# A change to a kernel

A Trainium2 kernel in raw Bass. Each change is traced through the code before it is run; then its result is given, and at the end why.

## The inputs

From the reference program:

~~~python
kernel_name = 'mk_flamingo_gated_d1_seqx_r4_33f162'
~~~

The reference program's inputs, by name, type and shape:

~~~text
x: float32 [4, 512, 512]
ctx_1024: float32 [4, 512, 256]
g_xattn: float32 [1]
g_ffn: float32 [1]
L0_xattn_in_proj_w: float32 [512, 256]
L0_xattn_conv_w: float32 [512, 4]
L0_xattn_conv_b: float32 [512]
L0_xattn_x_proj_w: float32 [48, 512]
L0_xattn_dt_proj_w: float32 [512, 16]
L0_xattn_dt_proj_b: float32 [512]
L0_xattn_A_log: float32 [512, 16]
L0_xattn_D: float32 [512]
L0_ffn_w1: float32 [2048, 512]
L0_ffn_g1: float32 [512]
L0_ffn_w2: float32 [2048, 512]
L0_ffn_g2: float32 [512]
L0_ffn_w3: float32 [512, 2048]
L0_ffn_g3: float32 [2048]
~~~

## The kernel

This version passes the check below. Parts that the changes do not touch are left out, as marked.

~~~python
from contextlib import ExitStack
import numpy as np
import concourse.bass as bass
from concourse import mybir
F32 = mybir.dt.float32
BF16 = mybir.dt.bfloat16
F16 = mybir.dt.float16
F8 = mybir.dt.float8e4
ALU = mybir.AluOpType
ACT = mybir.ActivationFunctionType
AX = mybir.AxisListType
P = 128
B, L, D = 4, 512, 512
DM, NS, DR, DC = 256, 16, 16, 4
H = 2048
ET = D // P
Q = 4
NH = NS // 4
KQ = B * ET
LAG_A, LAG_B, LAG_C, LAG_D, LAG_E = 4, 5, 6, 7, 8
FIRST = KQ - LAG_C
NB = 5
XB = 3
WCH = 12
MAGIC = float(1.5 * 2**23)
OFFSET16 = 1536.0
QMAGIC = MAGIC + float(np.float16(OFFSET16).view(np.uint16))
TERN_AT = 9
ARTANH_HALF = 0.5493061443340549
LN_EPS, RMS_EPS = 1e-5, 1e-8
def ring_order():
    jobs = [("winT", 0), ("winT", 1), ("xprojT", 0), ("dtwT", 0), ("ctxT", 0, 0), ("ctxT", 0, 1)]
    jobs += [("inproj", 0, e) for e in range(ET)] + [("xproj", 0), ("dt", 0), ("ctxT", 1, 0), ("ctxT", 1, 1)]
    for k in range(KQ):
        b, et = divmod(k, ET)
        nxt = b + 1 < B
        ftb, ftc, ftd = k - LAG_B, k - LAG_C, k - LAG_D
        for q in range(Q):
            s = Q * k + q
            if q == 0:
                if nxt:
                    jobs.append(("inproj", b + 1, et))
                if ftc >= 0:
                    jobs += [(m, ftc, c) for c in (2, 3) for m in ("gate", "up")]
            if q == 1 and ftd >= 0:
                jobs += [("hT", ftd, 0), ("hT", ftd, 1)]
            if q == 2:
                if k + 1 < KQ:
                    jobs.append(("dt", k + 1))
                if k >= 1:
                    jobs.append(("yzT", k - 1))
                if ftb >= 0:
                    jobs.append(("aT", ftb))
            if TERN_AT < s <= TERN_AT + WCH:
                jobs += [("wT", s - TERN_AT - 1, i) for i in range(4)]
            if q == 0 and nxt and et == ET - 1:
                jobs.append(("xproj", b + 1))
            if q == 2 and ftb >= 0:
                jobs += [(m, ftb, c) for c in (0, 1) for m in ("gate", "up")]
            if q == 3:
                if ftd >= 0:
                    jobs.append(("down", ftd))
                if et == ET - 1 and b + 2 < B:
                    jobs += [("ctxT", b + 2, 0), ("ctxT", b + 2, 1)]
            if s == TERN_AT - 1:
                jobs.append(("wsum", 0))
    for ft in range(FIRST, KQ + 1):
        if ft < KQ:
            jobs += [(m, ft, c) for c in (2, 3) for m in ("gate", "up")]
        jobs += [("hT", ft - 1, 0), ("hT", ft - 1, 1)]
        if ft == FIRST:
            jobs.append(("yzT", KQ - 1))
        if ft + 1 < KQ:
            jobs.append(("aT", ft + 1))
            jobs += [(m, ft + 1, c) for c in (0, 1) for m in ("gate", "up")]
        jobs.append(("down", ft - 1))
    return jobs
ORDER = ring_order()
RING = {job: n for n, job in enumerate(ORDER)}
def abs_chunks(s):
    if s >= 8:
        return []
    k, q = divmod(s, Q)
    return {0: [6 * k], 1: [6 * k + 1], 2: [6 * k + 2, 6 * k + 3], 3: [6 * k + 4, 6 * k + 5]}[q]
def flamingo_block(nc, x, ctx_in, g_xattn, g_ffn, in_proj_w, conv_w, conv_b, x_proj_w, dt_proj_w, dt_proj_b,
                   A_log, D_skip, w1, g1, w2, g2, w3, g3, out):
    scratch = nc.dram_tensor("bc_scratch", [B, 2 * NS, L], F32).ap()
    with ExitStack() as ctx:
        def sb(name, shape, dt=F32):
            return ctx.enter_context(nc.sbuf_tensor(name, shape, dt))
        def psum(name, shape, dt=F32):
            return ctx.enter_context(nc.psum_tensor(name, shape, dt))
        def sem(name):
            return ctx.enter_context(nc.semaphore(name))
# ... lines 95 to 126 left out
        xdbl = sb("xdbl", [DR + 2 * NS, L])
        delta = sb("delta", [P, 2, L])
        du = sb("du", [P, 2, L])
        skip = sb("skip", [P, 2, L])
        b_rep = sb("b_rep", [P, 2, NH, L])
        c_rep = sb("c_rep", [P, NH, L])
# ... lines 133 to 148 left out
        deq = sb("deq", [P, 2, 2])
        a12T = sb("a12T", [P, 2, ET, P], BF16)
        h = sb("h", [P, 2, H])
        h_ss = sb("h_ss", [P, 3])
# ... lines 153 to 189 left out
        sp_corr = sem("sp_corr")
        sp_log1p = sem("sp_log1p")
        delta_done = sem("delta_done")
        act_seq = sem("act_seq")
        du_done = sem("du_done")
# ... lines 195 to 216 left out
        aT_done = sem("aT_done")
# ... lines 218 to 236 left out
        def bank(job):
            return ring[RING[job] % NB]
        def filled(eng, job):
            eng.wait_ge(full[RING[job] % NB], RING[job] // NB + 1)
        def freed_by(job):
            kind, i = job[0], job[1]
            c = job[2] if len(job) > 2 else 0
            return {
                "winT": (win_done, i + 1), "xprojT": (win_done, 3), "dtwT": (win_done, 4),
                "ctxT": (ctxT_done, 2 * i + c + 1), "inproj": (conv_done, ET * i + c + 1),
                "xproj": (xdbl_done, i + 1), "dt": (sp_relu, i + 1), "yzT": (x1_done, i + 1),
                "aT": (aT_done, i + 1), "gate": (silu_done, 4 * i + c + 1), "up": (h_done, 4 * i + c + 1),
                "hT": (hT_act if c else hT_dve, i + 1), "down": (o_done, i + 1),
                "wsum": (w_mean, 1), "wT": (wT_done, 4 * i + c + 1),
            }[kind]
        def bank16(job):
            return bank(job)[:, :].bitcast(F16)
        def low_half(words):
            return words.bitcast(F16).rearrange("p (d half) -> p d half", half=2)[:, :, 0]
        def chunk_src(c):
            m, r = divmod(c, 4)
            if m < 2:
                w = (w1, w2)[m]
                return w[512 * r:512 * (r + 1), :].rearrange("(t p) d -> p t d", p=P)
            return w3[P * r:P * (r + 1), :].rearrange("p (t d) -> p t d", d=512)
        def chunk_buf(j):
            return h[:, j % 2, :].rearrange("p (t d) -> p t d", t=4)
        def chunk_ld(j):
            return ld_w[j % 2], 16 * (j // 2 + 1)
        def wT_dst(c, i):
            m, r = divmod(c, 4)
            if m < 2:
                return (w1T, w2T)[m][:, i, 512 * r:512 * (r + 1)]
            return w3T[:, 4 * i:4 * i + 4, P * r:P * (r + 1)]
        def wT_src(c, i):
            part = bank(("wT", c, i))[:, :]
            return part if c < 8 else part.rearrange("p (a d) -> p a d", a=4)
        block = ctx.enter_context(nc.Block())
        @block.sync
        def _(sp):
# ... lines 277 to 292 left out
            def load_b(b):
                sp.wait_ge(xdbl_done, b + 1)
                sp.dma_start(scratch[b], xdbl[DR:DR + 2 * NS, :]).then_inc(sc_out, 16)
                sp.wait_ge(sc_out, 16 * (b + 1))
                if b >= 2:
                    sp.wait_ge(dbu_done, 16 * (b - 1))
                for lo in range(4):
                    sp.dma_start(b_rep[32 * lo:32 * lo + 32, b % 2, :, :],
                                 scratch[b, NH * lo:NH * (lo + 1), :].partition_broadcast(32))\
                      .then_inc(ld_b[b % 2], 16)
            def load_c(b):
                if b >= 1:
                    sp.wait_ge(hc_done, 16 * b)
                for lo in range(4):
                    sp.dma_start(c_rep[32 * lo:32 * lo + 32, :, :],
                                 scratch[b, NS + NH * lo:NS + NH * (lo + 1), :].partition_broadcast(32))\
                      .then_inc(ld_c, 16)
            def load_x1(b):
                if b >= XB:
                    sp.wait_ge(st_out[b % XB], 16 * ET * (b // XB))
                sp.dma_start(x1[:, b % XB, :, :], x[b].rearrange("(t p) d -> p t d", p=P)).then_inc(ld_x1[b % XB], 16)
            def load_xt(k):
                b, et = divmod(k, ET)
                if k >= 2:
                    sp.wait_ge(yz_done, k - 1)
                sp.dma_start(xt[:, k % 2, :], x[b, P * et:P * (et + 1), :]).then_inc(ld_xt[k % 2], 16)
            def load_chunk(j):
                if 2 <= j < WCH + 2:
                    sp.wait_ge(w_abs, j - 1)
                if j >= WCH + 2:
                    filled(sp, ("wT", j - WCH - 2, 3))
                sp.dma_start(chunk_buf(j), chunk_src(j % WCH)).then_inc(chunk_ld(j)[0], 16)
            def store_out(ft):
                b, t = divmod(ft, ET)
                sp.wait_ge(o_done, ft + 1)
                sp.dma_start(out[b, P * t:P * (t + 1), :], x1[:, b % XB, t, :]).then_inc(st_out[b % XB], 16)
# ... lines 329 to 339 left out
            for k in range(KQ):
                b, et = divmod(k, ET)
                if et == 0 and b + 2 < B:
                    sp.wait_ge(ctxT_done, 2 * (b + 2))
                    sp.dma_start(ctx_nat[:, :, :], ctx_in[b + 2].rearrange("(t p) d -> p t d", p=P))\
                      .then_inc(ld_ctx, 16)
                for q in range(Q):
                    s = Q * k + q
                    if q == 1 and k >= LAG_E:
                        store_out(k - LAG_E)
                    if q == 2 and 1 <= k and k + 1 < KQ:
                        load_xt(k + 1)
                    for c in abs_chunks(s):
                        load_chunk(c + 2)
                    if TERN_AT < s < TERN_AT + WCH - 1:
                        load_chunk(s - TERN_AT + WCH + 1)
                    if et == ET - 1 and b + 1 < B:
                        if q == 1:
                            load_b(b + 1)
                        if q == 2:
                            load_x1(b + 1)
                if et == ET - 1 and b + 1 < B:
                    load_c(b + 1)
            for ft in range(KQ - LAG_E, KQ):
# ... lines 364 to 368 left out
        def _(pool):
            g = nc.gpsimd
            n = [0]
            def link(ins):
                n[0] += 1
                ins.then_inc(pool_seq, 1)
                pool.wait_ge(pool_seq, n[0])
# ... lines 376 to 393 left out
            g.memset(minus_magic[:, :], -MAGIC).then_inc(masks, 1)
            def mul_du(k):
                pool.wait_ge(sp_log1p, k + 1)
                g.tensor_tensor(delta[:, k % 2, :], delta[:, k % 2, :], skip[:, k % 2, :], ALU.add)\
                 .then_inc(delta_done, 1)
                pool.wait_ge(delta_done, k + 1)
                pool.wait_ge(u_done, ET * (k // ET + 1))
                if k >= 2:
                    pool.wait_ge(du_bc, Q * (k - 1))
                g.tensor_tensor(du[:, k % 2, :], delta[:, k % 2, :], u[:, k % ET, :], ALU.mult).then_inc(du_done, 1)
            def mul_gains(ft):
                pool.wait_ge(xn_done, ft + 1)
                if ft == 0:
                    pool.wait_ge(ld_g, 16 * 3)
                g.tensor_tensor(a12[:, 0, :], a12[:, 1, :], g1b[:, :], ALU.mult).then_inc(a_mul, 1)
                pool.wait_ge(a_mul, 2 * ft + 1)
                g.tensor_tensor(a12[:, 1, :], a12[:, 1, :], g2b[:, :], ALU.mult).then_inc(a_mul, 1)
            def gated_y(k):
                pool.wait_ge(y_done, k + 1)
                pool.wait_ge(z_done, k + 1)
                g.tensor_tensor(yz[:, :], yz[:, :], xt[:, k % 2, :], ALU.mult).then_inc(yz_done, 1)
            def h_gain(ft, i):
                half = slice(H // 2 * i, H // 2 * (i + 1))
                pool.wait_ge(hss_done, 2 * ft + i + 1)
                g.tensor_tensor(h[:, ft % 2, half], h[:, ft % 2, half], g3b[:, half], ALU.mult).then_inc(h_mul, 1)
            def hidden_rstd(ft):
                pool.wait_ge(h_ms, ft + 1)
                g.tensor_tensor(h_sc[:, 1:2], h_sc[:, 0:1], half_neg[:, :], ALU.pow).then_inc(h_rstd, 1)
            def row_rstd(ft):
                pool.wait_ge(fvar, ft + 1)
                g.tensor_tensor(fsc[:, 1:2], fsc[:, 0:1], half_neg[:, :], ALU.pow).then_inc(frstd, 1)
            mul_du(0)
            for k in range(KQ):
                b, et = divmod(k, ET)
                fta, ftb, ftc = k - LAG_A, k - LAG_B, k - LAG_C
                for q in range(Q):
                    s = Q * k + q
                    if q == 1 and k >= 1:
                        gated_y(k - 1)
                    if q in (1, 2) and ftc >= 0:
                        h_gain(ftc, q - 1)
                    if q == 3:
                        if fta >= 0:
                            row_rstd(fta)
                        if ftc >= 0:
                            hidden_rstd(ftc)
                        if k + 1 < KQ:
                            mul_du(k + 1)
                    pool.wait_ge(scan_done, s + 1)
                    if s % 16 == 0:
# ... lines 444 to 446 left out
                    if q == 0:
                        pool.wait_ge(zvar, k + 1)
                        g.tensor_tensor(zsc[:, 1:2], zsc[:, 0:1], half_neg[:, :], ALU.pow).then_inc(zrstd, 1)
                        if ftb >= 0:
                            mul_gains(ftb)
            gated_y(KQ - 1)
            mul_gains(FIRST + 1)
            h_gain(FIRST, 0)
            for ft in range(FIRST, KQ):
                h_gain(ft, 1)
                hidden_rstd(ft)
                if ft == FIRST:
                    row_rstd(ft + 2)
                if ft + 2 < KQ:
# ... lines 461 to 466 left out
        def _(act):
            a = nc.scalar
            n = [0]
            EXP_LN = "natural_log_exp_and_others"
# ... lines 471 to 473 left out
            def copy_out(job, dst, src, done):
                filled(act, job)
                a.activation(dst, src, ACT.Copy).then_inc(done, 1)
            for i in range(2):
                copy_out(("winT", i), w_inT[:, i, :], bank(("winT", i))[:, :], win_done)
# ... lines 479 to 481 left out
            def ctx_evac(b):
                for i in range(2):
                    copy_out(("ctxT", b, i), ctxT[:, i, :], bank(("ctxT", b, i))[:, :], ctxT_done)
            def tap(b, et):
                job, m = ("inproj", b, et), ET * b + et
                filled(act, job)
                if m == 0:
                    act.wait_ge(ld_small, 64)
                if b >= 1:
                    act.wait_ge(du_done, m - ET + 1)
                    act.wait_ge(skip_done, m - ET + 1)
                a.activation(u[:, et, :], bank(job)[:, :], ACT.Identity, bias=convb_col[:, et:et + 1],
                             scale=conv_col[:, et, DC - 1:DC]).then_inc(tap_done, 1)
            def silu_u(b, et):
                act.wait_ge(conv_done, ET * b + et + 1)
                a.activation(u[:, et, :], u[:, et, :], ACT.Silu).then_inc(u_done, 1)
            def xproj_evac(b):
                job = ("xproj", b)
                filled(act, job)
                if b >= 1:
                    act.wait_ge(sc_out, 16 * b)
                a.activation(xdbl[:, :], bank(job)[0:DR + 2 * NS, :], ACT.Copy).then_inc(xdbl_done, 1)
            def a_link(ins):
                n[0] += 1
                ins.then_inc(act_seq, 1)
                act.wait_ge(act_seq, n[0])
            def softplus(k):
                et, kk = k % ET, k % 2
                job = ("dt", k)
                if k >= 2:
                    act.wait_ge(du_bc, Q * (k - 1))
                    act.wait_ge(du_done, k - 1)
                    act.wait_ge(y_done, k - 1)
                filled(act, job)
                bias = dtb_col[:, et:et + 1]
                a.activation(delta[:, kk, :], bank(job)[:, :], ACT.Abs, bias=bias).then_inc(act_seq, 1)
                n[0] += 1
                a.activation(skip[:, kk, :], bank(job)[:, :], ACT.Relu, bias=bias).then_inc(sp_relu, 1)
                act.wait_ge(act_seq, n[0])
                a_link(a.activation(delta[:, kk, :], delta[:, kk, :], ACT.Exp, scale=-1.0))
                a.activation(du[:, kk, :], delta[:, kk, :], ACT.Copy, bias=1.0).then_inc(sp_w, 1)
                act.wait_ge(sp_w, k + 1)
                if k >= 1:
                    act.wait_ge(sp_log1p, k)
                ftc = k - 1 - LAG_C
                if ftc >= 0:
                    act.wait_ge(hss_done, 2 * (ftc + 1))
                a.activation(work[:, :], du[:, kk, :], ACT.Ln).then_inc(sp_log, 1)
            def skip_mul(k):
                et = k % ET
                act.wait_ge(delta_done, k + 1)
                a.activation(skip[:, k % 2, :], u[:, et, :], ACT.Copy, scale=d_col[:, et:et + 1]).then_inc(skip_done, 1)
            def exps(s):
                act.wait_ge(dl_bc, s + 1)
                if s == 0:
                    act.wait_ge(a_done, 2)
                    act.wait_ge(masks, 7)
                if s >= 2:
                    act.wait_ge(scan_done, s - 1)
                for i in range(NH):
                    ins = a.activation(dA[:, s % 2, i, 1:L], dl_ps[:, 1:L], ACT.Exp,
                                       scale=a_neg[:, s % 16, i:i + 1])
                ins.then_inc(exp_done, 1)
            def gate_silu(ft, c):
                job = ("gate", ft, c)
                filled(act, job)
                act.wait_ge(deq_done, ft + 1)
                a.activation(h[:, ft % 2, 512 * c:512 * c + 512], bank(job)[:, :], ACT.Silu,
                             scale=deq[:, ft % 2, 0:1]).then_inc(silu_done, 1)
            def normalise(ft):
                act.wait_ge(fbias, ft + 1)
                if ft >= 1:
                    filled(act, ("aT", ft - 1))
                a.activation(a12[:, 1, :], x1[:, (ft // ET) % XB, ft % ET, :], ACT.Identity,
                             bias=fsc[:, 2:3], scale=fsc[:, 1:2]).then_inc(xn_done, 1)
            def quant(ft):
                act.wait_ge(a_scale, ft + 1)
                for i in range(2):
                    a.activation(a12[:, i, :], a12[:, i, :], ACT.Copy, bias=QMAGIC,
                                 scale=aq[:, i:i + 1]).then_inc(a_quant, 1)
            ctx_evac(0)
            act.wait_ge(ld_alog, 64)
            a.activation(a_neg[:, :, :], a_neg[:, :, :], ACT.Exp).then_inc(a_done, 1)
            for et in range(ET):
                tap(0, et)
            for et in range(ET):
                silu_u(0, et)
            a.preload_act_table_set(EXP_LN)
            xproj_evac(0)
            softplus(0)
            exps(0)
            ctx_evac(1)
            def quant_hidden(ft):
                act.wait_ge(h_scale, ft + 1)
                a.activation(h[:, ft % 2, :], h[:, ft % 2, :], ACT.Copy, bias=QMAGIC, scale=h_sc[:, 4:5])\
                 .then_inc(h_quant, 1)
            def square_sum(ft, i):
                act.wait_ge(h_done, 4 * ft + 2 * (i + 1))
                act.wait_ge(sp_log1p, min(ft + LAG_C + 1, KQ))
                if ft >= 1:
                    act.wait_ge(h_ms, ft)
                if 2 * ft + i > 0:
                    act.wait_ge(hss_done, 2 * ft + i)
                a.activation(squares, h[:, ft % 2, H // 2 * i:H // 2 * (i + 1)], ACT.Square,
                             accum_out=h_ss[:, i:i + 1]).then_inc(hss_done, 1)
            def evac_hT(ft):
                job = ("hT", ft, 1)
                filled(act, job)
                a.activation(hT[:, 8:16, :].rearrange("p a b -> p (a b)"), bank16(job), ACT.Copy, bias=-OFFSET16)\
                 .then_inc(hT_act, 1)
            for k in range(KQ):
                b, et = divmod(k, ET)
                fta, ftb, ftc, ftd = k - LAG_A, k - LAG_B, k - LAG_C, k - LAG_D
                nxt = b + 1 < B
                silu_late = ftc < 0 and et < ET - 1
                for q in range(Q):
                    s = Q * k + q
                    if q == 0:
                        if ftb >= 0:
                            normalise(ftb)
                        skip_mul(k)
                        if nxt:
                            tap(b + 1, et)
                    if q == 1:
                        if nxt and not silu_late:
                            silu_u(b + 1, et)
                        if ftc >= 0:
                            gate_silu(ftc, 2)
                            gate_silu(ftc, 3)
                        if not silu_late:
                            a.preload_act_table_set(EXP_LN)
                    if q == 3:
                        if silu_late:
                            silu_u(b + 1, et)
                        act.wait_ge(zbias, k + 1)
                        a.activation(xt[:, k % 2, :], xt[:, k % 2, :], ACT.Silu, bias=zsc[:, 2:3],
                                     scale=zsc[:, 1:2]).then_inc(z_done, 1)
                        if ftb >= 0:
                            gate_silu(ftb, 0)
                            gate_silu(ftb, 1)
                        if k + 1 < KQ:
                            a.preload_act_table_set(EXP_LN)
                    if s + 1 < Q * KQ:
                        exps(s + 1)
                    if q == 0:
                        if ftd >= 0:
                            quant_hidden(ftd)
                        if ftc >= 0:
                            square_sum(ftc, 0)
                    if q == 1:
                        if ftc >= 0:
                            square_sum(ftc, 1)
                        if ftd >= 0:
                            evac_hT(ftd)
                        if nxt and et == ET - 1:
                            xproj_evac(b + 1)
                        if ftb >= 0:
                            quant(ftb)
                    if q == 2 and k + 1 < KQ:
                        softplus(k + 1)
                    if TERN_AT < s <= TERN_AT + WCH:
                        c = s - TERN_AT - 1
                        for i in range(4):
                            filled(act, ("wT", c, i))
                            a.activation(wT_dst(c, i), wT_src(c, i), ACT.Sign, bias=minus_magic[:, :], saturate=False)\
                             .then_inc(wT_done, 1)
                    if q == 3 and et == ET - 1 and b + 2 < B:
                        ctx_evac(b + 2)
                    for c in abs_chunks(s):
                        act.wait_ge(*chunk_ld(c))
                        a.activation(chunk_buf(c), chunk_buf(c), ACT.Abs, accum_out=wsum[:, c:c + 1])\
                         .then_inc(w_abs, 1)
                    if s == TERN_AT - 1:
                        act.wait_ge(w_scale, 1)
                        a.activation(at[:, 6, :], at[:, 5, :], ACT.Ln).then_inc(at_ln, 1)
            normalise(FIRST + 1)
            quant_hidden(FIRST - 1)
            square_sum(FIRST, 0)
            for ft in range(FIRST, KQ + 1):
                if ft < KQ:
                    gate_silu(ft, 2)
                    gate_silu(ft, 3)
                if ft + 1 < KQ:
                    quant(ft + 1)
                if ft < KQ:
                    square_sum(ft, 1)
                evac_hT(ft - 1)
                if ft > FIRST and ft + 2 < KQ:
                    normalise(ft + 2)
                if ft + 1 < KQ:
                    gate_silu(ft + 1, 0)
                    gate_silu(ft + 1, 1)
                if ft == FIRST:
                    normalise(ft + 2)
                if ft + 1 < KQ:
                    square_sum(ft + 1, 0)
                if ft < KQ:
                    quant_hidden(ft)
        @block.vector
        def _(dve):
            v = nc.vector
            n = [0]
            def mark(ins):
                n[0] += 1
                ins.then_inc(dve_seq, 1)
                return n[0]
            def after(count):
                dve.wait_ge(dve_seq, count)
            def link(ins):
                after(mark(ins))
            def conv_tap(b, et, shift):
                job, m = ("inproj", b, et), ET * b + et
                dve.wait_ge(tap_done, m + 1)
                filled(dve, job)
                return v.scalar_tensor_tensor(u[:, et, shift:L], bank(job)[:, 0:L - shift],
                                              conv_col[:, et, DC - 1 - shift:DC - shift], u[:, et, shift:L],
                                              ALU.mult, ALU.add)
            dve.wait_ge(a_done, 1)
            v.tensor_scalar(a_neg[:, :, :], a_neg[:, :, :], -1.0, None, ALU.mult).then_inc(a_done, 1)
            for et in range(ET):
                for shift in (1, 2):
                    link(conv_tap(0, et, shift))
                conv_tap(0, et, 3).then_inc(conv_done, 1)
            def lost_digits(k):
                dve.wait_ge(sp_w, k + 1)
                v.scalar_tensor_tensor(delta[:, k % 2, :], du[:, k % 2, :], -1.0, delta[:, k % 2, :],
                                       ALU.add, ALU.subtract).then_inc(sp_corr, 1)
            def log1p(k):
                dve.wait_ge(sp_corr, k + 1)
                dve.wait_ge(sp_log, k + 1)
                v.tensor_tensor(delta[:, k % 2, :], work[:, :], delta[:, k % 2, :], ALU.subtract).then_inc(sp_log1p, 1)
            lost_digits(0)
            log1p(0)
            def add_input(s):
                b = s // 16
                dve.wait_ge(du_bc, s + 1)
                if s % 16 == 0:
                    dve.wait_ge(ld_b[b % 2], 64 * (b // 2 + 1))
                if s >= 4:
                    dve.wait_ge(sum_done, (s - 4) // 2 + 1)
                v.tensor_tensor(hb[:, s % 4, :, :], du_ps[:, :].unsqueeze(1).to_broadcast([P, NH, L]),
                                b_rep[:, b % 2, :, :], ALU.mult).then_inc(dbu_done, 1)
            def scan(s):
                dve.wait_ge(exp_done, s + 1)
                dve.wait_ge(dbu_done, s + 1)
                flat = hb[:, s % 4, :, :].rearrange("p a l -> p (a l)")
                v.tensor_tensor_scan(flat, dA[:, s % 2, :, :].rearrange("p a l -> p (a l)"), flat, 0.0,
                                     ALU.mult, ALU.add).then_inc(scan_done, 1)
            def evac_magic(job, dst, signal):
                filled(dve, job)
                v.tensor_scalar(dst, bank16(job), -OFFSET16, None, ALU.add).then_inc(signal, 1)
            def mul_up(ft, c):
                job = ("up", ft, c)
                filled(dve, job)
                dve.wait_ge(silu_done, 4 * ft + c + 1)
                dst = h[:, ft % 2, 512 * c:512 * c + 512]
                v.scalar_tensor_tensor(dst, bank(job)[:, :], deq[:, ft % 2, 1:2], dst, ALU.mult, ALU.mult).then_inc(h_done, 1)
            def add_scan(k):
                bb, e2 = divmod(k, ET)
                job = ("yzT", k)
                filled(dve, job)
                if k == 0:
                    dve.wait_ge(gate_done, 1)
                if e2 == 0:
                    dve.wait_ge(ld_x1[bb % XB], 16 * (bb // XB + 1))
                dst = x1[:, bb % XB, :, P * e2:P * (e2 + 1)]
                v.scalar_tensor_tensor(dst, bank(job)[:, :].rearrange("p (t e) -> p t e", e=P),
                                       gates[:, 0:1], dst, ALU.mult, ALU.add).then_inc(x1_done, 1)
            def row_stats(ft):
                if ft % ET == 0:
                    dve.wait_ge(x1_done, ET * (ft // ET + 1))
                return v.bn_stats(fst[:, :], x1[:, (ft // ET) % XB, ft % ET, :])
            def row_var():
                v.tensor_scalar(fsc[:, 0:1], fmv[:, 1:2], 1.0 + RMS_EPS, RMS_EPS * LN_EPS,
                                ALU.mult, ALU.add).then_inc(fvar, 1)
            def row_bias(ft):
                dve.wait_ge(frstd, ft + 1)
                v.tensor_scalar(fsc[:, 2:3], fmv[:, 0:1], fsc[:, 1:2], -1.0, ALU.mult, ALU.mult).then_inc(fbias, 1)
            def quant_scales(ft, between):
                dve.wait_ge(a_mul, 2 * ft + 2)
                red = mark(v.tensor_reduce(am[:, :], a12[:, :, :], AX.X, ALU.max, apply_absolute_value=True))
                between(0)
                after(red)
                clip = mark(v.tensor_scalar(am[:, :], am[:, :], 1e-4, 1.0 / 127.0, ALU.max, ALU.mult))
                between(1)
                after(clip)
                v.reciprocal(aq[:, :], am[:, :]).then_inc(a_scale, 1)
                if ft >= 2:
                    dve.wait_ge(silu_done, 4 * (ft - 1))
                    dve.wait_ge(h_done, 4 * (ft - 1))
                v.tensor_tensor(deq[:, ft % 2, :], am[:, :], alpha[:, 0:2], ALU.mult)\
                 .then_inc(deq_done, 1)
            def weight_scales():
                dve.wait_ge(w_abs, WCH)
                v.tensor_reduce(wtot[:, :], wsum[:, :].rearrange("p (m c) -> p m c", c=4), AX.X, ALU.add)\
                 .then_inc(w_tot, 1)
                filled(dve, ("wsum", 0))
                v.tensor_scalar(wm[:, :], bank(("wsum", 0))[:, 0:3], 1.0 / (H * D), None, ALU.mult).then_inc(w_mean, 1)
                dve.wait_ge(w_mean, 1)
                link(v.tensor_scalar(at[:, 0, :], wm[:, :], RMS_EPS, None, ALU.add))
                link(v.tensor_scalar(at[:, 1, :], at[:, 0, :], 2 * ARTANH_HALF, None, ALU.mult))
                v.reciprocal(w_inv[:, :], at[:, 1, :])
                link(v.tensor_scalar(at[:, 2, :], wm[:, :], -1.0, 1.0, ALU.mult, ALU.add))
                link(v.reciprocal(at[:, 3, :], at[:, 2, :]))
                v.scalar_tensor_tensor(at[:, 5, :], wm[:, :], 1.0, at[:, 3, :], ALU.add, ALU.mult).then_inc(w_scale, 1)
                link(v.tensor_tensor(at[:, 4, :], wm[:, :], wm[:, :], ALU.mult))
                link(v.tensor_scalar(at[:, 1, :], at[:, 4, :], 1.0 / 17.0, None, ALU.mult))
                for odd in (15, 13, 11, 9, 7, 5, 3):
                    link(v.scalar_tensor_tensor(at[:, 1, :], at[:, 1, :], 1.0 / odd, at[:, 4, :], ALU.add, ALU.mult))
                link(v.scalar_tensor_tensor(alpha[:, :], at[:, 1, :], 1.0, wm[:, :], ALU.add, ALU.mult))
                link(v.tensor_scalar(at_mask[:, :], wm[:, :], 0.25, None, ALU.is_ge))
            def alpha_large():
                dve.wait_ge(at_ln, 1)
                link(v.tensor_scalar(at[:, 7, :], at[:, 6, :], 0.5, None, ALU.mult))
                link(v.copy_predicated(alpha[:, :], at_mask[:, :], at[:, 7, :]))
                dve.wait_ge(gate_done, 1)
                link(v.tensor_tensor(alpha[:, 2:3], alpha[:, 2:3], gates[:, 1:2], ALU.mult))
            def add_skip(k):
                dve.wait_ge(sum_done, 2 * (k + 1))
                dve.wait_ge(skip_done, k + 1)
                if k >= 1:
                    filled(dve, ("yzT", k - 1))
                v.tensor_tensor(yz[:, :], y_ps[:, :], skip[:, k % 2, :], ALU.add).then_inc(y_done, 1)
            def output(ft):
                b, t = divmod(ft, ET)
                job = ("down", ft)
                filled(dve, job)
                dst = x1[:, b % XB, t, :]
                v.scalar_tensor_tensor(dst, bank(job)[:, :], h_deq[:, :], dst, ALU.mult, ALU.add).then_inc(o_done, 1)
            def hidden_deq(ft):
                if ft >= 1:
                    dve.wait_ge(o_done, ft)
                link(v.tensor_scalar(h_deq[:, :], h_sc[:, 3:4], alpha[:, 2:3], 1.0 / 127.0, ALU.mult, ALU.mult))
            def square_total(ft):
                dve.wait_ge(hss_done, 2 * (ft + 1))
                return mark(v.tensor_tensor(h_ss[:, 2:3], h_ss[:, 0:1], h_ss[:, 1:2], ALU.add))
            def mean_square(ft):
                v.tensor_scalar(h_sc[:, 0:1], h_ss[:, 2:3], 1.0 / H, RMS_EPS, ALU.mult, ALU.add).then_inc(h_ms, 1)
            def hidden_max(ft, i):
                dve.wait_ge(h_mul, 2 * ft + i + 1)
                return mark(v.tensor_reduce(h_max[:, i:i + 1], h[:, ft % 2, H // 2 * i:H // 2 * (i + 1)], AX.X, ALU.max,
                                            apply_absolute_value=True))
            def hidden_scales(ft, between):
                after(hidden_max(ft, 1))
                link(v.tensor_tensor(h_sc[:, 2:3], h_max[:, 0:1], h_max[:, 1:2], ALU.max))
                dve.wait_ge(h_rstd, ft + 1)
                clip = mark(v.tensor_scalar(h_sc[:, 3:4], h_sc[:, 2:3], h_sc[:, 1:2], 1e-4, ALU.mult, ALU.max))
                between()
                after(clip)
                link(v.reciprocal(h_sc[:, 5:6], h_sc[:, 3:4]))
                v.tensor_scalar(h_sc[:, 4:5], h_sc[:, 5:6], h_sc[:, 1:2], 127.0, ALU.mult, ALU.mult)\
                 .then_inc(h_scale, 1)
            def evac_hT(ft):
                evac_magic(("hT", ft, 0), hT[:, 0:8, :].rearrange("p a b -> p (a b)"), hT_dve)
            def evac_aT(ft):
                evac_magic(("aT", ft), a12T[:, :, :, :].rearrange("p m a b -> p (m a b)"), aT_done)
            for k in range(KQ):
                b, et = divmod(k, ET)
                fta, ftb, ftc, ftd, fte = k - LAG_A, k - LAG_B, k - LAG_C, k - LAG_D, k - LAG_E
                nxt = b + 1 < B
                for q in range(Q):
                    s = Q * k + q
                    add_input(s)
                    if q == 1 and k >= 1:
                        add_skip(k - 1)
                    if q == 2 and ftc >= 0:
                        ss = square_total(ftc)
                        hidden_max(ftc, 0)
                    scan(s)
                    if q == 0 and fte >= 0:
                        output(fte)
                    if q == 0:
# ... lines 854 to 863 left out
                        if k >= 1:
                            dve.wait_ge(z_done, k)
                        v.tensor_scalar(zsc[:, 0:1], zmv[:, 1:2], LN_EPS, None, ALU.add).then_inc(zvar, 1)
                        if nxt:
                            after(taps)
                            conv_tap(b + 1, et, 3).then_inc(conv_done, 1)
                        if ftd >= 0:
                            hidden_deq(ftd)
                    if q == 1:
                        if ftc >= 0:
                            mul_up(ftc, 2)
                            mul_up(ftc, 3)
                        dve.wait_ge(zrstd, k + 1)
                        v.tensor_scalar(zsc[:, 2:3], zmv[:, 0:1], zsc[:, 1:2], -1.0, ALU.mult, ALU.mult)\
                         .then_inc(zbias, 1)
                        if ftb >= 0:
                            quant_scales(ftb, lambda i: evac_hT(ftd) if ftd >= 0 and i == 0 else None)
                    if q == 2:
                        if ftb >= 0:
                            evac_aT(ftb)
                        if ftc >= 0:
                            after(ss)
                            mean_square(ftc)
                        if k >= 1:
                            add_scan(k - 1)
                        if fta >= 0:
                            st = mark(row_stats(fta))
                        if k + 1 < KQ:
                            lost_digits(k + 1)
                        if fta >= 0:
                            after(st)
                            st = mark(v.bn_aggr(fmv[:, :], fst[:, :]))
                        if k + 1 < KQ:
                            log1p(k + 1)
                        if fta >= 0:
                            after(st)
                            row_var()
                    if q == 3:
                        if ftb >= 0:
                            mul_up(ftb, 0)
                            mul_up(ftb, 1)
                        if ftc >= 0:
                            hidden_scales(ftc, lambda: row_bias(fta))
                        elif fta >= 0:
                            row_bias(fta)
                    if TERN_AT <= s < TERN_AT + WCH:
                        c = s - TERN_AT
                        dve.wait_ge(*chunk_ld(WCH + c))
                        v.tensor_scalar(h[:, c % 2, :], h[:, c % 2, :], w_inv[:, c // 4:c // 4 + 1], MAGIC,
                                        ALU.mult, ALU.add).then_inc(w_tern, 1)
                    if s == TERN_AT - 1:
                        weight_scales()
                    if s == TERN_AT:
                        alpha_large()
            output(FIRST - 2)
            add_skip(KQ - 1)
            for ft in range(FIRST, KQ + 1):
                if ft < KQ:
                    mul_up(ft, 2)
                    mul_up(ft, 3)
                if ft == FIRST:
                    quant_scales(ft + 1, lambda i: None)
                hidden_deq(ft - 1)
                evac_hT(ft - 1)
                if ft + 1 < KQ:
                    evac_aT(ft + 1)
                if ft < KQ:
                    ss = square_total(ft)
                    hidden_max(ft, 0)
                    after(ss)
                    mean_square(ft)
                if ft == FIRST:
                    add_scan(KQ - 1)
                    link(row_stats(ft + 2))
                    link(v.bn_aggr(fmv[:, :], fst[:, :]))
                    row_var()
                if ft + 1 < KQ:
                    mul_up(ft + 1, 0)
                    mul_up(ft + 1, 1)
                if ft == FIRST:
                    row_bias(ft + 2)
                if ft + 3 < KQ:
                    link(row_stats(ft + 3))
                    link(v.bn_aggr(fmv[:, :], fst[:, :]))
                    row_var()
# ... lines 949 to 956 left out
        def _(pe):
            mm, tr = nc.tensor.matmul, nc.tensor.transpose
            def take(job):
                n = RING[job]
                if n >= NB:
                    pe.wait_ge(*freed_by(ORDER[n - NB]))
                return bank(job), full[n % NB]
            def transpose4(job, src, rows=P, cols=P, step=P):
                dst, done = take(job)
                for t in range(4):
                    ins = tr(dst[0:cols, step * t:step * t + rows], src(t), ident[0:rows, 0:rows])
                ins.then_inc(done, 1)
# ... lines 969 to 975 left out
            def ctx_transpose(b):
                pe.wait_ge(ld_ctx, 16 * (b + 1))
                for i in range(2):
                    transpose4(("ctxT", b, i), lambda t: ctx_nat[:, t, P * i:P * (i + 1)])
            def in_proj(b, et):
                pe.wait_ge(ctxT_done, 2 * (b + 1))
                if b == 0:
                    pe.wait_ge(win_done, 2)
                dst, done = take(("inproj", b, et))
                for i in range(2):
                    ins = mm(dst[:, :], w_inT[:, i, P * et:P * (et + 1)], ctxT[:, i, :], start=(i == 0), stop=(i == 1))
                ins.then_inc(done, 1)
            def x_proj(b, ets):
                job = ("xproj", b)
                dst, done = take(job) if 0 in ets else (bank(job), full[RING[job] % NB])
                pe.wait_ge(win_done, 3)
                for et in ets:
                    pe.wait_ge(u_done, ET * b + et + 1)
                    ins = mm(dst[0:DR + 2 * NS, :], w_xT[:, et, :], u[:, et, :], start=(et == 0), stop=(et == ET - 1))
                if ET - 1 in ets:
                    ins.then_inc(done, 1)
            def dt_proj(k):
                et = k % ET
                dst, done = take(("dt", k))
                pe.wait_ge(win_done, 4)
                pe.wait_ge(xdbl_done, k // ET + 1)
                mm(dst[:, :], w_dtT[:, P * et:P * (et + 1)], xdbl[0:DR, :], start=True, stop=True).then_inc(done, 1)
            def bcast_delta(s):
                k, q = divmod(s, Q)
                pe.wait_ge(delta_done, k + 1)
                if s == 0:
                    pe.wait_ge(masks, 2)
                if s >= 1:
                    pe.wait_ge(exp_done, s)
                mm(dl_ps[:, :], sel_q[:, q, :], delta[:, k % 2, :], start=True, stop=True).then_inc(dl_bc, 1)
            def bcast_du(s):
                k, q = divmod(s, Q)
                pe.wait_ge(du_done, k + 1)
                if s >= 1:
                    pe.wait_ge(dbu_done, s)
                mm(du_ps[:, :], sel_q[:, q, :], du[:, k % 2, :], start=True, stop=True).then_inc(du_bc, 1)
            def sum_states(p):
                k = p // 2
                pe.wait_ge(hc_done, 2 * p + 2)
                if p % 2 == 0 and k >= 1:
                    pe.wait_ge(y_done, k)
                for i in range(NH):
                    for s in (2 * p, 2 * p + 1):
                        q = s % Q
                        ins = mm(y_ps[32 * q:32 * q + 32, :], sel_s[:, :], hb[:, s % 4, i, :],
                                 start=(i == 0), stop=(i == NH - 1))
                ins.then_inc(sum_done, 1)
            def gate_up(ft, c):
                if ft == 0 and c == 0:
                    pe.wait_ge(wT_done, 4 * WCH)
                pe.wait_ge(aT_done, ft + 1)
                for m, (name, w) in enumerate((("gate", w1T), ("up", w2T))):
                    dst, done = take((name, ft, c))
                    for t in range(ET):
                        ins = mm(dst[:, :], a12T[:, m, t, :], w[:, t, 512 * c:512 * (c + 1)],
                                 start=(t == 0), stop=(t == ET - 1))
                    ins.then_inc(done, 1)
            def transpose_w(s):
                if not TERN_AT < s <= TERN_AT + WCH:
                    return
                c = s - TERN_AT - 1
                pe.wait_ge(w_tern, c + 1)
                for i in range(4):
                    transpose4(("wT", c, i), lambda t: chunk_buf(c)[:, t, P * i:P * (i + 1)] if c < 8
                               else chunk_buf(c)[:, i, P * t:P * (t + 1)])
# ... lines 1046 to 1055 left out
            def transpose_hidden(ft):
                pe.wait_ge(h_quant, ft + 1)
                for j in range(2):
                    take(("hT", ft, j))
                    for t in range(8):
                        ins = tr(bank16(("hT", ft, j))[:, P * t:P * (t + 1)],
                                 low_half(h[:, ft % 2, P * (8 * j + t):P * (8 * j + t + 1)]), ident16[:, :])
                    ins.then_inc(full[RING["hT", ft, j] % NB], 1)
            def transpose_yz(k):
                pe.wait_ge(yz_done, k + 1)
                transpose4(("yzT", k), lambda t: yz[:, P * t:P * (t + 1)])
            def transpose_rows(ft):
                take(("aT", ft))
                for i in range(2):
                    pe.wait_ge(a_quant, 2 * ft + i + 1)
                    for t in range(4):
                        ins = tr(bank16(("aT", ft))[:, P * (4 * i + t):P * (4 * i + t + 1)],
                                 low_half(a12[:, i, P * t:P * (t + 1)]), ident16[:, :])
                ins.then_inc(full[RING["aT", ft] % NB], 1)
            def down(ft):
                pe.wait_ge(hT_dve, ft + 1)
                pe.wait_ge(hT_act, ft + 1)
                dst, done = take(("down", ft))
                for t in range(H // P):
                    ins = mm(dst[:, :], hT[:, t, :], w3T[:, t, :], start=(t == 0), stop=(t == H // P - 1))
                ins.then_inc(done, 1)
            for k in range(KQ):
                b, et = divmod(k, ET)
                nxt = b + 1 < B
                ftb, ftc, ftd = k - LAG_B, k - LAG_C, k - LAG_D
                for q in range(Q):
                    s = Q * k + q
                    more = s + 1 < Q * KQ
                    if q == 0 and nxt:
                        in_proj(b + 1, et)
                    if q < 3:
                        bcast_delta(s + 1)
                    if q == 0:
                        bcast_du(s + 1)
                        if k >= 1:
                            sum_states(2 * k - 1)
                        if ftc >= 0:
                            gate_up(ftc, 2)
                            gate_up(ftc, 3)
                        transpose_w(s)
                        if nxt and et == ET - 1:
                            x_proj(b + 1, range(ET - 1))
                    if q == 1:
                        bcast_du(s + 1)
                        if ftd >= 0:
                            transpose_hidden(ftd)
                        transpose_w(s)
                        if nxt and et == ET - 1:
                            x_proj(b + 1, range(ET - 1, ET))
                    if q == 2:
                        if k + 1 < KQ:
                            dt_proj(k + 1)
                        if k >= 1:
                            transpose_yz(k - 1)
                        if ftb >= 0:
                            transpose_rows(ftb)
                        bcast_du(s + 1)
                        transpose_w(s)
                        if ftb >= 0:
                            gate_up(ftb, 0)
                            gate_up(ftb, 1)
                    if q == 3:
                        sum_states(2 * k)
                        if more:
                            bcast_delta(s + 1)
                            bcast_du(s + 1)
                        transpose_w(s)
                        if ftd >= 0:
                            down(ftd)
                        if et == ET - 1 and b + 2 < B:
                            ctx_transpose(b + 2)
                    if s == TERN_AT - 1:
                        dst, done = take(("wsum", 0))
                        pe.wait_ge(w_tot, 1)
                        mm(dst[:, 0:3], ones[:, :], wtot[:, :], start=True, stop=True).then_inc(done, 1)
            sum_states(2 * KQ - 1)
            for ft in range(FIRST, KQ + 1):
                if ft < KQ:
                    gate_up(ft, 2)
                    gate_up(ft, 3)
                transpose_hidden(ft - 1)
                if ft == FIRST:
                    transpose_yz(KQ - 1)
                if ft + 1 < KQ:
# ... lines 1145 to 1148 left out
_INS = ['x', 'ctx_1024', 'g_xattn', 'g_ffn', 'L0_xattn_in_proj_w', 'L0_xattn_conv_w', 'L0_xattn_conv_b',
        'L0_xattn_x_proj_w', 'L0_xattn_dt_proj_w', 'L0_xattn_dt_proj_b', 'L0_xattn_A_log', 'L0_xattn_D',
        'L0_ffn_w1', 'L0_ffn_g1', 'L0_ffn_w2', 'L0_ffn_g2', 'L0_ffn_w3', 'L0_ffn_g3']
_OUTS = [((4, 512, 512), 'float32')]
def kernel(**inputs):
# ... lines 1154 to 1159 left out
    for name in _INS:
        a = _np.ascontiguousarray(inputs[name])
        arrays[f"in_{name}_dram"] = a
        args.append(nc.dram_tensor(f"in_{name}_dram", a.shape, _mybir.dt.from_np(a.dtype), kind="ExternalInput").ap())
    for i, (shape, dtype) in enumerate(_OUTS):
        dt = _mybir.dt.from_np(_np.dtype(dtype))
        args.append(nc.dram_tensor(f"out_{i}_dram", shape, dt, kind="ExternalOutput").ap())
# ... lines 1167 to 1171 left out
~~~

## The check

Each version is built for the chip and then run in the instruction-level simulator with its race detector on. The run must end, and the outputs must be finite and agree with the reference within bounds. A version can fail by a data race, a semaphore race, a deadlock, NaN or inf, wrong values, a read of memory that it has not written, or a refusal by the build. The simulator fills memory that was never written with NaN and refuses most reads of bytes that still belong to an earlier tile. The race detector takes semaphore waits and drains, with what follows from them, as order. Queue order serves between TensorE's matmuls and transposes, except in the row-tile case below; on another engine it does not order a compute instruction's write after an earlier compute instruction's read, whatever the distance. It also counts as data races, when nothing orders them, two engines on one PSUM bank and 32-partition quadrant, reads included; two matmuls from different row tiles of one tiling mode into one bank and quadrant; and two Pool instructions in which different Q7 cores both read or both write the same 16 partitions, the cores being counted from each operand's start partition. A wait on an engine's compute instruction covers its earlier compute instructions. Most reads of SBUF or PSUM bytes last written under another tensor's name are refused, padding included.

## Change 1, to the kernel above

~~~diff
--- before.py
+++ after.py
@@ -25,6 +25,7 @@
 MAGIC = float(1.5 * 2**23)
 OFFSET16 = 1536.0
 QMAGIC = MAGIC + float(np.float16(OFFSET16).view(np.uint16))
+ALPHA_AT = 15
 TERN_AT = 9
 ARTANH_HALF = 0.5493061443340549
 LN_EPS, RMS_EPS = 1e-5, 1e-8
@@ -575,6 +576,10 @@
                 act.wait_ge(h_scale, ft + 1)
                 a.activation(h[:, ft % 2, :], h[:, ft % 2, :], ACT.Copy, bias=QMAGIC, scale=h_sc[:, 4:5])\
                  .then_inc(h_quant, 1)
+            def evac_aT(ft):
+                filled(act, ("aT", ft))
+                a.activation(a12T[:, :, :, :].rearrange("p m a b -> p (m a b)"), bank16(("aT", ft)), ACT.Copy,
+                             bias=-OFFSET16).then_inc(aT_done, 1)
             def square_sum(ft, i):
                 act.wait_ge(h_done, 4 * ft + 2 * (i + 1))
                 act.wait_ge(sp_log1p, min(ft + LAG_C + 1, KQ))
@@ -626,8 +631,6 @@
                     if q == 0:
                         if ftd >= 0:
                             quant_hidden(ftd)
-                        if ftc >= 0:
-                            square_sum(ftc, 0)
                     if q == 1:
                         if ftc >= 0:
                             square_sum(ftc, 1)
@@ -637,6 +640,8 @@
                             xproj_evac(b + 1)
                         if ftb >= 0:
                             quant(ftb)
+                    if q == 2 and ftb >= 0:
+                        evac_aT(ftb)
                     if q == 2 and k + 1 < KQ:
                         softplus(k + 1)
                     if TERN_AT < s <= TERN_AT + WCH:
@@ -647,6 +652,8 @@
                              .then_inc(wT_done, 1)
                     if q == 3 and et == ET - 1 and b + 2 < B:
                         ctx_evac(b + 2)
+                    if q == 3 and ftb >= 0 and ftb < FIRST:
+                        square_sum(ftb, 0)
                     for c in abs_chunks(s):
                         act.wait_ge(*chunk_ld(c))
                         a.activation(chunk_buf(c), chunk_buf(c), ACT.Abs, accum_out=wsum[:, c:c + 1])\
@@ -660,9 +667,10 @@
             for ft in range(FIRST, KQ + 1):
                 if ft < KQ:
                     gate_silu(ft, 2)
-                    gate_silu(ft, 3)
                 if ft + 1 < KQ:
                     quant(ft + 1)
+                if ft < KQ:
+                    gate_silu(ft, 3)
                 if ft < KQ:
                     square_sum(ft, 1)
                 evac_hT(ft - 1)
@@ -785,6 +793,7 @@
                 link(v.reciprocal(at[:, 3, :], at[:, 2, :]))
                 v.scalar_tensor_tensor(at[:, 5, :], wm[:, :], 1.0, at[:, 3, :], ALU.add, ALU.mult).then_inc(w_scale, 1)
                 link(v.tensor_tensor(at[:, 4, :], wm[:, :], wm[:, :], ALU.mult))
+            def alpha_small():
                 link(v.tensor_scalar(at[:, 1, :], at[:, 4, :], 1.0 / 17.0, None, ALU.mult))
                 for odd in (15, 13, 11, 9, 7, 5, 3):
                     link(v.scalar_tensor_tensor(at[:, 1, :], at[:, 1, :], 1.0 / odd, at[:, 4, :], ALU.add, ALU.mult))
@@ -879,8 +888,6 @@
                         if ftb >= 0:
                             quant_scales(ftb, lambda i: evac_hT(ftd) if ftd >= 0 and i == 0 else None)
                     if q == 2:
-                        if ftb >= 0:
-                            evac_aT(ftb)
                         if ftc >= 0:
                             after(ss)
                             mean_square(ftc)
@@ -913,7 +920,8 @@
                                         ALU.mult, ALU.add).then_inc(w_tern, 1)
                     if s == TERN_AT - 1:
                         weight_scales()
-                    if s == TERN_AT:
+                    if s == ALPHA_AT:
+                        alpha_small()
                         alpha_large()
             output(FIRST - 2)
             add_skip(KQ - 1)
@@ -924,9 +932,9 @@
                 if ft == FIRST:
                     quant_scales(ft + 1, lambda i: None)
                 hidden_deq(ft - 1)
-                evac_hT(ft - 1)
                 if ft + 1 < KQ:
                     evac_aT(ft + 1)
+                evac_hT(ft - 1)
                 if ft < KQ:
                     ss = square_total(ft)
                     hidden_max(ft, 0)
@@ -1118,9 +1126,10 @@
                         transpose_w(s)
                         if ftb >= 0:
                             gate_up(ftb, 0)
+                        sum_states(2 * k)
+                        if ftb >= 0:
                             gate_up(ftb, 1)
                     if q == 3:
-                        sum_states(2 * k)
                         if more:
                             bcast_delta(s + 1)
                             bcast_du(s + 1)
~~~

### Trace

1. Hunks in order.
 - Constant `ALPHA_AT = 15` is added.
 - ACT gets an `evac_aT` that reads ring bank `("aT", ft)` as fp16, writes `a12T`, and increments `aT_done`.
 - ACT q 0 loses `square_sum(ftc, 0)`, which touches `h`, `squares`, `h_ss` and `hss_done`.
 - ACT q 2 calls `evac_aT(ftb)` before `softplus(k + 1)`.
 - ACT q 3 gains `square_sum(ftb, 0)` for ftb below FIRST.
 - ACT tail: `quant(ft + 1)` moves ahead of `gate_silu(ft, 3)`.
 - DVE `weight_scales` is split, and its second half becomes `alpha_small`.
 - DVE q 2 loses `evac_aT(ftb)`.
 - `alpha_small` and `alpha_large` run at s 15.
 - DVE tail: `evac_aT(ft + 1)` now precedes `evac_hT(ft - 1)`.
 - PE: `sum_states(2 * k)` moves from q 3 to q 2, between `gate_up(ftb, 0)` and `gate_up(ftb, 1)`.

2. Is `evac_aT` on ACT legal, and does it overwrite `a12T` too early? Its form is that of ACT's `evac_hT`: fp16 read of a PSUM bank, Copy with `bias=-OFFSET16`, bf16 out to SBUF. The Trainium skill's PSUM page allows ScalarE to read any dtype at a multiple of its size. The last old readers of `a12T` are `gate_up(ftb - 1, 2)` and `(.., 3)`, on PE at q 0. `filled(act, ("aT", ft))` meets the increment of the later `transpose_rows`, which covers those matmuls. The new readers wait on `pe.wait_ge(aT_done, ft + 1)`. Both sides are ordered.

3. `aT_done` now has two incrementing engines: ACT for ft 0..10 (k 5..15), and DVE for ft 11..15 in the tail. Can DVE's increment 12 satisfy a wait meant for 11? DVE needs the bank of `("aT", 11)` filled. By `ring_order` that job follows the ft 10 gate jobs, and `gate_up(10, ..)` has already waited for 11. The two sources are serial.

4. Does ACT at q 2 block on itself? `transpose_rows` needs `a_quant`, given by `quant(ftb)` at q 1. At k 5 the ring job five before `("aT", 0)` is `("wT", 11, 1)`, freed by ACT at s 21. At k 7 it is `("up", 1, 3)`, freed by `mul_up` on DVE at q 1. At k 15 it is again an `up` of chunk 3, because `xproj` is only inserted when a next batch exists. Neither depends on a later ACT instruction. `("gate", ftb, 1)` reuses the bank of `("dt", k + 1)`, freed by `sp_relu` in the `softplus` that follows `evac_aT`; that evacuation needs only `transpose_rows`, already issued. No cycle here.

5. Did DVE lose order with its removed wait? The next write of `aq` is `quant_scales(ft + 1)`, which waits on `a_mul`. Pool raises that after `xn_done`, and ACT raises `xn_done` after the earlier `quant`. ACT's read of `aq` is therefore still ahead of the write.

6. Moved `square_sum(ftb, 0)`: at k 5, ft 0, q 3, it waits `h_done` 2, `sp_log1p` min(7, 16) = 7, and nothing else.
 - `softplus(6)` and `log1p(6)` at q 2 give 7. `gate_silu(0, 0)` and `(0, 1)` precede it on ACT in the same q 3, so `mul_up` can give `h_done` 2.
 - At k 10, ft 5, it waits `h_done` 22, `sp_log1p` 12, `h_ms` 5 and `hss_done` 10. `mean_square(4)` runs at q 2 of k 10, and `square_sum(4, 1)` ran at q 1.
 - At k 14, ft 9 is the last; k 15 is excluded by `ftb < FIRST`, and the tail keeps `square_sum(FIRST, 0)`.
 - `softplus` writes `work` after `hss_done` 2(k - 5), which includes every earlier square sum. The counts agree.

7. The alpha split: is `alpha` read before s 15? The printed readers are `quant_scales` and `hidden_deq`, from k 5 (s 20). `w_inv` stays in `weight_scales`, with links after its reciprocal, so ternarising at s 9 is ordered. `at[:, 4, :]` is linked before `alpha_small` uses it. `alpha_small` ends in links, and `alpha_large` waits `at_ln`, raised by ACT at s 8. This closes.

8. `sum_states(2 * k)` at q 2 waits `hc_done` 4k + 2 and `y_done` k. Pool's products for s = 4k and 4k + 1 depend on scans whose inputs PE issued earlier, and `add_skip(k - 1)` runs on DVE at q 1. Pool's `h_gain(ftc, 0)` at q 1 needs `hss_done` 2·ftc + 1, which ACT now raises at q 3 of k - 1. The lines that increment `hc_done` are left out; nothing printed makes them depend on later PE work.

9. ACT tail at ft = FIRST = 16 - 6 = 10: the order is `gate_silu(10, 2)`, `quant(11)`, `gate_silu(10, 3)`. `quant` begins with `act.wait_ge(a_scale, ft + 1)`, so it needs `a_scale` 12. Which instruction makes the twelfth increment? The main DVE loop calls `quant_scales(ftb, ..)` for ftb 0..10, eleven increments. The twelfth is `if ft == FIRST: quant_scales(ft + 1, lambda i: None)` in the DVE tail.

10. What stands before that call on DVE? `mul_up(ft, 2)` then `mul_up(ft, 3)`, each with `dve.wait_ge(silu_done, 4 * ft + c + 1)`. For ft 10, chunk 3, that is 44. `silu_done` has 40 from ft 0..9, 42 after `gate_silu(10, 0)` and `(10, 1)` at k 15 q 3, and 43 after chunk 2 in the tail. The 44th is `gate_silu(10, 3)`, now behind `quant(11)` on ACT.

11. Could the wait be met otherwise? ACT stands at `a_scale` 12 with 11, and DVE stands at `silu_done` 44 with 43. Each engine runs its instructions in program order, and the semaphore wait sits in front of the one that would release the other. The left-out DVE lines at the end of the tail come after the blocked one in program order. Those inside q 0 of the main loop sit between `output(fte)` and `zvar`, while every ft of the main loop already has its printed `quant_scales` at q 1. A closed cycle between ACT and DVE, on every schedule.

12. Tail swap on DVE, `evac_aT(11)` before `evac_hT(9)`: at ft 10 the ring job five before `("aT", 11)` is `("gate", 10, 3)`, freed by `silu_done` 44. PE therefore waits on the same missing increment. At ft 11 it is `("up", 11, 2)`, freed by `mul_up`. The swap alone adds no cycle.

13. Weighing: the main-loop changes hold by their waits. The tail reorder of `quant(ft + 1)` before `gate_silu(ft, 3)` blocks at its first trip, whatever the timing. No race found earlier competes with it. The forecast is a run that stops after the main loop, with ACT, DVE and then PE and Pool waiting.

Verdict before the run: it deadlocks (chance of passing: 3 in 100).

### Result

The version deadlocked.

~~~text
DeadlockException: Deadlock detected!
simulate(): machine quiescent with 23 timeline(s) still parked — deadlock:
  core 0 I-2077: parked on SemWait { wait: SyncWait { sync_type: semaphore, id: 165, ant_name: Some("a_scale"), wait_mode: sem_ge_imm, wait_value: Some(12), wait_reg: None }, receive_overhead_ns: 8 }
  core 0 I-224: parked on SemWait { wait: SyncWait { sync_type: semaphore, id: 179, ant_name: Some("o_done"), wait_mode: sem_ge_imm, wait_value: Some(10), wait_reg: None }, receive_overhead_ns: 0 }
  core 0 I-3746: parked on SemWait { wait: SyncWait { sync_type: semaphore, id: 168, ant_name: Some("silu_done"), wait_mode: sem_ge_imm, wait_value: Some(44), wait_reg: None }, receive_overhead_ns: 7 }
  core 0 I-6289: parked on SemWait { wait: SyncWait { sync_type: semaphore, id: 168, ant_name: Some("silu_done"), wait_mode: sem_ge_imm, wait_value: Some(44), wait_reg: None }, receive_overhead_ns: 12 }
  core 0 I-722: parked on SemWait { wait: SyncWait { sync_type: semaphore, id: 171, ant_name: Some("hss_done"), wait_mode: sem_ge_imm, wait_value: Some(22), wait_reg: None }, receive_overhead_ns: 35 }
[cut]
~~~

## Trying a fix

Steps 9 to 11 found this cycle: the wait for `a_scale` 12 is ACT's `quant(11)`, and a wait for `silu_done` 44 is DVE's `mul_up(10, 3)`. The repair must put `gate_silu(ft, 3)` before `quant(ft + 1)` again; moving `quant_scales` instead would rest on left-out tail lines.

~~~diff
--- before.py
+++ after.py
@@ -668,8 +668,7 @@
                 if ft < KQ:
                     gate_silu(ft, 2)
+                    gate_silu(ft, 3)
                 if ft + 1 < KQ:
                     quant(ft + 1)
-                if ft < KQ:
-                    gate_silu(ft, 3)
                 if ft < KQ:
                     square_sum(ft, 1)
~~~

`gate_silu(10, 3)` gives `silu_done` 44 before ACT waits for `a_scale` 12, so DVE reaches `quant_scales(11)`. The patch adds no wait or count. What remains is a fault the deadlock hid: the DVE tail swap, or an order that rested on a left-out line. In the swap, `evac_aT(11)` needs only PE's row transposes, and the bank for `("up", 11, 0)` is freed by the `evac_hT(9)` that follows. A pass is likely. Chance of passing: 89 in 100.

The patched version passed the check.

The run confirms that ACT's restored tail order lets the check end; the patched version was not run on a chip. The patch cures the fault and gives up one part of the change, `quant(ft + 1)` ahead of `gate_silu(ft, 3)`. For the first trip, `quant_scales(11)` could instead go between `mul_up(10, 2)` and `mul_up(10, 3)`; no run tested that, and later trips rest on left-out lines.

## Why change 1 failed

The deciding rule is that an engine does not pass its own unmet wait; it is seen in the code and in the message. Before the change, ACT ran `gate_silu(ft, 3)` ahead of `quant(ft + 1)`, and that order protected these lines.

A chip would be harmed too (not run): the Trainium skill's hang page lists unsatisfiable semaphore waits as a cause of hangs.

The trace in hindsight. The forecast was right, and steps 9 to 11 decided it.

Step 4 has two false job names. 'At k 7 it is `("up", 1, 3)`': the jobs before `("aT", 2)` are yzT 6, dt 8, the two hT and then `("xproj", 2)`, freed by `xproj_evac` at q 1. 'At k 15 it is again an `up` of chunk 3': without dt it is `("gate", 9, 3)`, freed by ACT at q 1. Both are freed earlier on ACT, so the step's conclusion holds.

Step 8 rested on left-out `hc_done` lines, and step 6 on the unprinted definition of `squares`. The patched version keeps the changes of steps 2 to 8 and the swap of step 12, and it passed, which settles those doubts for the simulator, though no run tested one of them alone.

To carry over. When a semaphore-waiting call is moved ahead of a neighbour on the same engine, find the instruction that makes the awaited increment and follow what stands before it on its own queue, back to whether the displaced neighbour is needed there.
